# A change to a kernel

A Trainium2 kernel in Tile for eight cores. Each change is traced through the code before it is run; then its result is given, and at the end why.

## The inputs

From the reference program:

~~~python
kernel_name = 'mk_seq_postln_d1_jaxref_r4_78abd4'
~~~

The reference program's inputs, by name, type and shape, before any split over the cores:

~~~text
L0_attn_x: bfloat16 [8, 1024, 256]
L0_attn_c_attn_w: bfloat16 [768, 256]
L0_attn_c_attn_b: bfloat16 [768]
L0_attn_q2l_w: bfloat16 [32, 16]
L0_attn_q2l_b: bfloat16 [32]
L0_attn_kv2l_w: bfloat16 [32, 16]
L0_attn_kv2l_b: bfloat16 [32]
L0_attn_l2o_w: bfloat16 [16, 32]
L0_attn_l2o_b: bfloat16 [16]
L0_attn_wqk_w: bfloat16 [32, 32]
L0_attn_wqk_b: bfloat16 [32]
L0_attn_cproj_w: bfloat16 [256, 256]
L0_attn_cproj_b: bfloat16 [256]
L0_ffn_gate_w: bfloat16 [256, 8]
L0_ffn_w1: bfloat16 [8, 256, 512]
L0_ffn_b1: bfloat16 [8, 512]
L0_ffn_ln1_g: bfloat16 [8, 512]
L0_ffn_ln1_b: bfloat16 [8, 512]
L0_ffn_w2: bfloat16 [8, 512, 256]
L0_ffn_b2: bfloat16 [8, 256]
L0_ffn_ln_g: bfloat16 [256]
L0_ffn_ln_b: bfloat16 [256]
~~~

## The kernel

This version passes the check below. Parts that the changes do not touch are left out, as marked.

~~~python
import ml_dtypes
import numpy as np
import concourse.bass as bass
import concourse.tile as tile
from concourse.libnrt import ArmIdentity
from concourse.replica_groups import get_dma_mask_from_physical
from concourse import mybir
BF = mybir.dt.bfloat16
F32 = mybir.dt.float32
U32 = mybir.dt.uint32
ALU = mybir.AluOpType
ACTF = mybir.ActivationFunctionType
AX = mybir.AxisListType
T, C, H, HD, L = 1024, 256, 16, 16, 32
NT = 8
E, DH = 8, 512
# ... lines 17 to 19 left out
VW = 17
CHUNKS = (((0, 1, 2, 3, 4, 5), 384), ((6, 7), 128))
# ... lines 22 to 29 left out
def _tables():
# ... lines 31 to 42 left out
    sel = np.zeros((128, 8, 128), np.float32)
# ... lines 44 to 48 left out
    on = np.ones((128, 128), np.float32)
# ... lines 50 to 60 left out
def kernel(tc, ins, outs):
    nc = tc.nc
    out = outs[0]
    V, S, PE, G, SY = nc.vector, nc.scalar, nc.tensor, nc.gpsimd, nc.sync
    g = lambda n: (lambda t: t[tuple(slice(None) for _ in t.shape)])(ins["L0_" + n])
# ... lines 66 to 70 left out
    with ExitStack() as st:
        cst = st.enter_context(tc.sbuf_pool(name="cst", bufs=1))
        wk = st.enter_context(tc.sbuf_pool(name="wk", bufs=2))
        pp = st.enter_context(tc.sbuf_pool(name="pp", bufs=6))
        ps_s = st.enter_context(tc.psum_pool(name="ps_s", bufs=3))
        ps_o = st.enter_context(tc.psum_pool(name="ps_o", bufs=1))
        ps_m = st.enter_context(tc.psum_pool(name="ps_m", bufs=2))
        ps_u = st.enter_context(tc.psum_pool(name="ps_u", bufs=2))
        pools = {"m": ps_m, "u": ps_u, "s": ps_s, "o": ps_o}
        rot = [0]
        def mps(shape, dt=F32, name="m", tag="m"):
# ... lines 82 to 87 stand in the diff
        tab = cst.tile([128, NS], BF, name="tab")
        def carve(cols, tag):
            whole = cst.tile([128, cols], BF, name=tag, tag=tag)
            at = [0]
            def take(shape):
# ... lines 93 to 95 left out
                assert at[0] <= cols
                if len(shape) == 3:
                    ap = ap.rearrange("p (a b) -> p a b", a=shape[1])
                elif len(shape) == 5:
# ... lines 100 to 104 left out
        cw = early([128, 6, C])
        SY.dma_start(out=tab[:], in_=small_d[:, :])
        SY.dma_start(out=cw[:], in_=g("attn_c_attn_w").rearrange("(c p) k -> p c k", p=128))
        SY.dma_start(out=xt[:, 0:2, :], in_=xsrc[:, 0:2, :])
# ... lines 109 to 112 left out
        S.dma_start(out=q2l[:], in_=g("attn_q2l_w")[:, :])
        S.dma_start(out=kv2l[:], in_=g("attn_kv2l_w")[:, :])
        S.dma_start(out=l2o[:], in_=g("attn_l2o_w")[:, :])
        S.dma_start(out=wqk[:], in_=g("attn_wqk_w")[:, :])
        cs = early([128, 2, T])
        S.dma_start(out=cs[:], in_=cs_d[:, :, :])
# ... lines 119 to 125 left out
        SY.dma_start(out=xt[:, 2:4, :], in_=xsrc[:, 2:4, :])
        cpw = cst.tile([128, 2, C], BF, name="cpw")
        SY.dma_start(out=cpw[:], in_=g("attn_cproj_w").rearrange("(c p) k -> p c k", p=128))
# ... lines 129 to 139 left out
        SY.dma_start(out=w1[:], in_=g("ffn_w1")[0].rearrange("(c p) h -> p c h", p=128))
        SY.dma_start(out=g1[:], in_=g("ffn_ln1_g")[0].partition_broadcast(128))
        SY.dma_start(out=b1[:], in_=g("ffn_b1"))
        be1r = cst.tile([8, DH], BF, name="be1r")
        b2b = cst.tile([128, E, C], BF, name="b2b")
        S.dma_start(out=be1r[:], in_=g("ffn_ln1_b"))
        SY.dma_start(out=xt[:, 4:8, :], in_=xsrc[:, 4:8, :])
        SY.dma_start(out=gf[:], in_=g("ffn_ln_g").partition_broadcast(128))
        SY.dma_start(out=bfi[:], in_=g("ffn_ln_b").partition_broadcast(128))
        SY.dma_start(out=b2b[:].rearrange("p e c -> p (e c)"), in_=g("ffn_b2").flatten().partition_broadcast(128))
# ... lines 150 to 165 left out
        for c, (ch, cap) in enumerate(CHUNKS):
# ... lines 167 to 170 left out
        for d, (ch, cap) in zip(xsd, CHUNKS):
            SY.dma_start(out=d[0:8 * cap, :].flatten().rearrange("(n p f) -> p n f", p=128, f=512), in_=zero[:].unsqueeze(1).to_broadcast([128, cap // 32, 512]))
        for e in range(E):
            SY.dma_start(out=w2[:, e], in_=g("ffn_w2")[e].rearrange("(c p) d -> p c d", p=128))
        def blockdiag(src_rep, n, w, mask, name):
            t = cst.tile([128, n, w], BF, name=name)
            V.tensor_tensor(out=t[:], in0=src_rep.unsqueeze(1).to_broadcast([128, n, w]),
                            in1=mask.unsqueeze(2).to_broadcast([128, n, w]), op=ALU.mult)
            return t
        def rep_transpose(src, rows_, width, reps, name):
            r = wk.tile([rows_, reps, width], BF, name="rp" + name, tag="rp")
            V.tensor_copy(out=r[:], in_=src.unsqueeze(1).to_broadcast([rows_, reps, width]))
            p = mps([reps * width, rows_], BF, name="rt" + name, tag="any")
            PE.transpose(p[:], r[:].rearrange("p a b -> p (a b)"), ident[0:rows_, 0:rows_])
            return p, r
        xT = early([128, 2, T])
        kT = cst.tile([128, 4, T], BF, name="kT", tag="kT")
        qzb = [(early if k == 0 else lambda sh: cst.tile(sh, BF, name="qz%d" % k))([128, 4, 2, 4, 128]) for k in range(4)]
        va = cst.tile([128, NT, H, VW], BF, name="va")
        for k in range(4):
            (V if k == 0 else G).memset(qzb[k][:].rearrange("p a b c d -> p (a b c d)").bitcast(U32), 0)
        V.memset(va[:, :, :, 16:17], 1.0)
        def xpose(t0, n, tag):
            ts = slice(t0 * 128, t0 * 128 + n * 128)
            for ic in range(2):
# ... lines 196 to 202 stand in the diff
        pk, kvrep = rep_transpose(kv2l[:], 32, 16, 8, "k")
        bdk = blockdiag(pk[:], 8, 32, m16, "bdk")
        pr = mps([32, 16], tag="any")
        PE.matmul(pr[:], lhsT=RT[0:32, :], rhs=kv2l[:], start=True, stop=True)
        kv2lR = cst.tile([32, 16], BF, name="kv2lR")
        V.tensor_copy(out=kv2lR[:], in_=pr[:])
# ... lines 209 to 211 left out
        for nm, bd, rc0 in (("q", bdq, 0), ("k", bdk, 2), ("r", bdkR, 2)):
            A[nm] = early([128, 2, 512])
            for ic in range(2):
                pa = mps([128, 512], name="pa", tag="any")
                for rc in range(2):
                    PE.matmul(pa[:, rc * 256:rc * 256 + 256], lhsT=cw[:, rc0 + rc, ic * 128:ic * 128 + 128],
                              rhs=bd[:].rearrange("p a b -> p (a b)"), start=True, stop=True, skip_group_check=True)
                S.copy(out=A[nm][:, ic, :], in_=pa[:])
# ... lines 220 to 222 left out
        pwr = mps([128, 128], tag="any")
        PE.matmul(pwr[:], lhsT=Rbd, rhs=wbd2, start=True, stop=True)
        wbdR = cst.tile([128, 128], BF, name="wbdR")
        V.tensor_copy(out=wbdR[:], in_=pwr[:])
        bias = cst.tile([128, 3, 4], F32, name="bias")
        for which, bd, rc0, colk in ((0, bdq, 0, 0), (1, bdk, 2, 1), (2, bdkR, 2, 1)):
            pb = mps([128, 4], tag="any")
            bd2 = bd[:].rearrange("p a b -> p (a b)")
            if which == 2:
                prb = mps([32, 1], tag="any")
# ... lines 233 to 244 left out
        pbw = mps([128, 1], tag="any")
        PE.matmul(pbw[:], lhsT=rep4[0:32, :], rhs=colb[:, 2:3], start=True, stop=True)
        V.tensor_copy(out=bwq[:], in_=pbw[:])
        pl = mps([32, 16], BF, tag="any")
        PE.transpose(pl[:], l2o[:], ident[0:16, 0:16])
        l2oT = cst.tile([32, 16], BF, name="l2oT")
        V.tensor_copy(out=l2oT[:], in_=pl[:])
        l2oTr = cst.tile([32, 8, 16], BF, name="l2oTr")
        V.tensor_copy(out=l2oTr[:], in_=l2oT[:].unsqueeze(1).to_broadcast([32, 8, 16]))
        kvrep2 = cst.tile([32, 8, 16], BF, name="kvrep2")
        V.tensor_copy(out=kvrep2[:], in_=kv2l[:].unsqueeze(1).to_broadcast([32, 8, 16]))
        pM = mps([128, 16], tag="any")
# ... lines 257 to 260 left out
        for ic in range(2):
            pa = mps([128, 256], name="pa", tag="any")
            for rc in range(2):
                PE.matmul(pa[:, rc * 128:rc * 128 + 128], lhsT=cw[:, 4 + rc, ic * 128:ic * 128 + 128], rhs=bdM2,
                          start=True, stop=True, skip_group_check=True)
            S.copy(out=Mv[:, ic, :], in_=pa[:])
        def project_gen(t0, n, tag, early_):
            N = n * 128
            ts = slice(t0 * 128, t0 * 128 + N)
            for grp in range(4):
                gs = slice(grp * 128, grp * 128 + 128)
                kr = {}
                for nm in ("q", "k", "r"):
                    p = mps([128, N], tag=tag)
                    for ic in range(2):
                        PE.matmul(p[:], lhsT=A[nm][:, ic, gs], rhs=xT[:, ic, ts], start=(ic == 0), stop=(ic == 1))
# ... lines 277 to 288 stand in the diff
                G.tensor_tensor(out=kT[:, grp, ts], in0=kr["kc"][:], in1=kr["kr"][:], op=ALU.add)
                pf = mps([128, N], tag=tag)
                PE.matmul(pf[:], lhsT=wbd2, rhs=kr["qc"][:], start=True, stop=False)
                PE.matmul(pf[:], lhsT=wbdR[:], rhs=kr["qs"][:], start=False, stop=True)
                qf = wk.tile([128, N], BF, name="qf", tag="qf")
                if early_:
                    S.activation(out=qf[:], in_=pf[:], func=ACTF.Identity, bias=bwq[:, 0:1])
                else:
                    V.tensor_scalar(out=qf[:], in0=pf[:], scalar1=bwq[:, 0:1], scalar2=None, op0=ALU.add)
                for pr in range(n // 2):
# ... lines 299 to 305 stand in the diff
                yield
            for k in range(n):
# ... lines 308 to 314 stand in the diff
        def prep_expert():
            wmine = earlyw([128, 1408])
            wc = earlyw([128, 2, DH])
            b1p = cst.tile([128, DH], BF, name="b1p")
            V.memset(b1p[:], 0.0)
            for k in range(3):
                src = b1[:] if k == 2 else w1[:, k, :]
                n = 1 if k == 2 else 128
                dst = b1p[0:1, :] if k == 2 else wc[:, k, :]
                sm = wk.tile([128, 1], F32, name="sm", tag="sm")
                V.tensor_reduce(out=sm[0:n], in_=src, op=ALU.add, axis=AX.X)
# ... lines 326 to 332 stand in the diff
            wp = earlyw([128, 2, DH])
# ... lines 334 to 346 stand in the diff
            for hc in range(4):
                PE.matmul(pG[:, 2, :], lhsT=wpT[:, hc, 128:256], rhs=wpT[:, hc, 128:256],
                          start=False, stop=(hc == 3), skip_group_check=True)
            S.mul(out=wmine[:, 1024:1152], in_=pG[:, 0, :], mul=1.0 / DH)
            S.mul(out=wmine[:, 1152:1280], in_=pG[:, 1, :], mul=2.0 / DH)
            S.mul(out=wmine[:, 1280:1408], in_=pG[:, 2, :], mul=1.0 / DH)
            wall = cst.tile([128, 8, 1408], BF, name="wall")
            with tc.collective(replica_groups=[list(range(8))], shared_outs=[wall[:]], sems=1) as cc:
                (recv,) = cc.sems
                cc.remote_dma_broadcast_einops(wall[:], wmine[:], remote_sem=recv, repeat="R p f -> S p R f")
                cc.wait_inc(recv, 16, acquire=[wall[:]])
            return wall
        x1 = cst.tile([128, NT, C], F32, name="x1")
        ebase = cst.tile([128, 1], F32, name="ebase")
        V.memset(ebase[:], float(np.e))
        iota8 = cst.tile([128, 8], F32, name="iota8")
        G.iota(iota8[:], pattern=[[1, 8]], base=0, channel_multiplier=0, allow_small_or_imprecise_dtypes=True)
        wgt = cst.tile([128, NT, 2], F32, name="wgt")
        fis = cst.tile([128, NT, 2], F32, name="fis")
        ohs = cst.tile([128, NT, 2, 8], F32, name="ohs")
        rls = cst.tile([128, NT, H], F32, name="rls")
        slots = cst.tile([128, NT, 2], U32, name="slots")
        runs = cst.tile([128, len(CHUNKS), 8], BF, name="runs")
        V.memset(runs[:], 0.0)
        pgs = mps([128, E], tag="any")
# ... lines 372 to 374 left out
        V.tensor_copy(out=gsum[:], in_=pgs[:])
        def rstd(var, n, name):
            ve = wk.tile([128, n], F32, name="ve" + name, tag="ve" + name)
            V.tensor_scalar(out=ve[:], in0=var, scalar1=EPS, scalar2=None, op0=ALU.add)
            rs = wk.tile([128, n], F32, name="rs" + name, tag="rs" + name)
            G.tensor_tensor(out=rs[:], in0=ve[:], in1=neghalf[:].to_broadcast([128, n]), op=ALU.pow)
            return rs
        def layernorm_stats(src, name):
# ... lines 383 to 386 left out
            return mv, rstd(mv[:, 1:2], 1, name)
        def attention(i, part=slice(None), O=None):
            with tc.high_priority():
                return attention_(i, part, O)
        def attention_(i, part, O):
            first = O is None
            if first:
                O = ps_o.tile([128, H * VW], F32, name="O", tag="o")
            order = [i] + list(range(i))
            for j in order[part]:
                for grp in range(4):
# ... lines 398 to 401 left out
                    S.activation(out=P[:], in_=ps[:].rearrange("p (a b) -> p a b", a=4), func=ACTF.Exp, scale=SCALE)
                    if j == i:
                        G.affine_select(out=P[:], in_=P[:], pattern=[[0, 4], [1, 128]], compare_op=ALU.is_ge,
                                        fill=0.0, base=0, channel_multiplier=-1)
                    for k in range(4):
                        h = 4 * grp + k
                        PE.matmul(O[:, h * VW:h * VW + VW], lhsT=P[:, k, :], rhs=va[:, j, h, :],
# ... lines 409 to 416 stand in the diff
                V.reciprocal(out=rl, in_=O3[:, :, 16])
                y = wk.tile([128, H, HD], BF, name="y", tag="y")
                V.tensor_tensor(out=y[:], in0=O3[:, :, 0:16], in1=rl.unsqueeze(2).to_broadcast([128, H, HD]), op=ALU.mult)
            y2 = y[:].rearrange("p h d -> p (h d)")
            pt = mps([128, 2, 128], BF)
            for fc in range(2):
                PE.transpose(pt[:, fc, :], y2[:, fc * 128:fc * 128 + 128], ident)
            yT = wk.tile([128, 2, 128], BF, name="yT", tag="yT")
            V.tensor_copy(out=yT[:], in_=pt[:])
            pz = mps([128, C])
            for fc in range(2):
                PE.matmul(pz[:], lhsT=yT[:, fc, :], rhs=cpT[:, fc, :], start=(fc == 0), stop=(fc == 1))
            xc = wk.tile([128, C], F32, name="xc", tag="xc")
            G.tensor_tensor(out=xc[:], in0=xt[:, i, :], in1=crow[:], op=ALU.add)
            r = wk.tile([128, C], F32, name="r", tag="r")
# ... lines 432 to 438 stand in the diff
            pt2 = mps([128, 2, 2, 128], BF)
# ... lines 440 to 446 stand in the diff
                for fc in range(2):
                    PE.matmul(pg[:, 0:8], lhsT=xhT[:, lo, fc, :], rhs=gw[:, fc, :], start=(lo + fc == 0), stop=(lo + fc == 2), skip_group_check=True)
            lg = wk.tile([128, E], F32, name="lg", tag="lg")
            V.tensor_tensor(out=lg[:], in0=pg[:, 0:8], in1=gsum[:], op=ALU.subtract)
# ... lines 451 to 454 left out
            fi = fis[:, i, :]
            V.tensor_copy(out=fi, in_=i8[:, 0:2])
            for k in range(2):
                V.tensor_scalar(out=ohs[:, i, k, :], in0=iota8[:], scalar1=fi[:, k:k + 1], scalar2=None, op0=ALU.is_equal)
# ... lines 459 to 463 left out
            V.tensor_scalar(out=dn[:], in0=ex[:], scalar1=1.0, scalar2=None, op0=ALU.add)
            V.reciprocal(out=wgt[:, i, 0:1], in_=dn[:])
            V.tensor_tensor(out=wgt[:, i, 1:2], in0=ex[:], in1=wgt[:, i, 0:1], op=ALU.mult)
            ci = [c for c, ch in enumerate(CHUNKS) if i in ch[0]][0]
            oh = wk.tile([128, E], BF, name="oh", tag="oh")
            V.tensor_tensor(out=oh[:], in0=ohs[:, i, 0, :], in1=ohs[:, i, 1, :], op=ALU.add)
# ... lines 470 to 477 stand in the diff
                for k in range(2):
                    gm = wall[:, 2 * ep + k, 1024:1408].rearrange("p (a b) -> p a b", a=3)
                    PE.matmul(pu[:, k, 0, :], lhsT=gm[:, 0, :], rhs=xhT[:, 0, 0, :], start=(k == 0), stop=True, skip_group_check=True)
                    PE.matmul(pu[:, k, 1, :], lhsT=gm[:, 1, :], rhs=xhT[:, 0, 0, :], start=False, stop=False, skip_group_check=True)
                    PE.matmul(pu[:, k, 1, :], lhsT=gm[:, 2, :], rhs=xhT[:, 0, 1, :], start=False, stop=True, skip_group_check=True)
                prod = wk.tile([128, 2, 2, 128], BF, name="prod", tag="prod")
                V.tensor_tensor(out=prod[:], in0=pu[:], in1=xhT[:, 0].unsqueeze(1).to_broadcast([128, 2, 2, 128]), op=ALU.mult)
                for k in range(2):
                    for fc in range(2):
                        PE.matmul(pu[:, k, 0, 0:1], lhsT=prod[:, k, fc, :], rhs=ones[:, 0:1],
                                  start=(k + fc == 0), stop=(fc == 1), skip_group_check=True)
# ... lines 489 to 511 stand in the diff
                sc = G.indirect_dma_start(out=xsd[ci][:], out_offset=bass.IndirectOffsetOnAxis(ap=slots[:, i, k:k + 1], axis=0),
                                          in_=xs[:], in_offset=None, oob_is_err=False)
                if i != CHUNKS[ci][0][0] or k:
                    tc.declare_no_dep(sc.ins, group="sc%d" % ci, reason="the scatters write distinct rows")
                tc.add_to_no_dep_group("sc%d" % ci, sc.ins)
        def experts(ci, wall, ptag):
            ch, cap = CHUNKS[ci]
            ns = cap // 128
            for e in range(E):
                xg = wk.tile([128, ns, C], BF, name="xg", tag="xg", bufs=3)
                SY.dma_start(out=xg[:], in_=xsd[ci][e * cap:e * cap + cap, :].rearrange("(s p) c -> p s c", p=128))
                pt = mps([128, 2, ns, 128], BF, tag=ptag)
                for q in range(ns):
                    for fc in range(2):
                        PE.transpose(pt[:, fc, q, :], xg[:, q, fc * 128:fc * 128 + 128], ident)
                xgT = wk.tile([128, 2, cap], BF, name="xgT", tag="xgT")
                V.tensor_copy(out=xgT[:], in_=pt[:].rearrange("p f s c -> p f (s c)"))
                a = wk.tile([128, 4, cap], BF, name="a", tag="a")
                for hc in range(4):
                    ph = ps_s.tile([128, 512], F32, name="ph", tag="s")
                    for fc in range(2):
                        PE.matmul(ph[:, 0:cap], lhsT=wall[:, e, fc * DH + hc * 128:fc * DH + hc * 128 + 128],
                                  rhs=xgT[:, fc, :], start=(fc == 0), stop=(fc == 1))
                    S.activation(out=a[:, hc, :], in_=ph[:, 0:cap], func=ACTF.Gelu, bias=be1c[:, hc, e:e + 1])
                yo = wk.tile([128, ns, C], BF, name="yo", tag="yo")
                for q in range(ns):
                    py = mps([128, C], name="py")
                    for hc in range(4):
                        PE.matmul(py[:], lhsT=a[:, hc, q * 128:q * 128 + 128], rhs=w2[:, e, hc, :], start=(hc == 0), stop=(hc == 3))
                    V.tensor_tensor(out=yo[:, q, :], in0=py[:], in1=b2b[:, e, :], op=ALU.add)
                SY.dma_start(out=yd[ci][e * cap:e * cap + cap, :].rearrange("(s p) c -> p s c", p=128), in_=yo[:])
        mines = [cst.tile([128, len(ch), C], BF, name="mine%d" % c) for c, (ch, cap) in enumerate(CHUNKS)]
        everys = [cst.tile([128, 8, len(ch) * C], BF, name="every%d" % c, tag="big%d" % (c + 1)) for c, (ch, cap) in enumerate(CHUNKS)]
        def rstd_pair(mv, name):
            ve = wk.tile([128, 2], F32, name="ve" + name, tag="ve" + name)
            V.tensor_scalar(out=ve[:], in0=mv[:, :, 1], scalar1=EPS, scalar2=None, op0=ALU.add)
            rs = wk.tile([128, 2], F32, name="rs" + name, tag="rs" + name)
            G.tensor_tensor(out=rs[:], in0=ve[:], in1=neghalf[:].to_broadcast([128, 2]), op=ALU.pow)
            return rs
        def stats_pair(mv, h, src, name):
# ... lines 552 to 560 stand in the diff
                for h in range(2):
                    t = ch[q + h]
                    ys = []
                    for k in range(2):
                        yk = wk.tile([128, C], BF, name="yk", tag="yk%d" % k, bufs=3)
                        G.indirect_dma_start(out=yk[:], out_offset=None, in_=yd[ci][:],
                                             in_offset=bass.IndirectOffsetOnAxis(ap=slots[:, t, k:k + 1], axis=0))
                        ys.append(yk)
                    acc = wk.tile([128, C], F32, name="acc", tag=("qc", "qs")[h])
                    V.scalar_tensor_tensor(out=acc[:], in0=ys[0][:], scalar=wgt[:, t, 0:1], in1=x1[:, t, :], op0=ALU.mult, op1=ALU.add)
                    V.scalar_tensor_tensor(out=acc[:], in0=ys[1][:], scalar=wgt[:, t, 1:2], in1=acc[:], op0=ALU.mult, op1=ALU.add)
                    stats_pair(mvf, h, acc[:], "f")
                    accs.append(acc)
                rs = rstd_pair(mvf, "f")
                for h in range(2):
                    t = ch[q + h]
                    n1 = wk.tile([128, C], F32, name="n1", tag=("kc", "kr")[h])
                    V.scalar_tensor_tensor(out=n1[:], in0=accs[h][:], scalar=mvf[:, h, 0:1], in1=gf[:], op0=ALU.subtract, op1=ALU.mult)
                    V.scalar_tensor_tensor(out=n1[:], in0=n1[:], scalar=rs[:, h:h + 1], in1=x1b[t][:], op0=ALU.mult, op1=ALU.add)
                    stats_pair(mvg, h, n1[:], "g")
                    n1s.append(n1)
                rs = rstd_pair(mvg, "g")
                nm = wk.tile([128, 2], F32, name="nm", tag="nm")
                V.scalar_tensor_tensor(out=nm[:], in0=mvg[:, :, 0], scalar=-1.0, in1=rs[:], op0=ALU.mult, op1=ALU.mult)
                for h in range(2):
                    S.activation(out=mines[ci][:, q + h, :], in_=n1s[h][:], func=ACTF.Identity, scale=rs[:, h:h + 1], bias=nm[:, h:h + 1])
        def values_flag():
            ok = wk.tile([128, NT * H], F32, name="ok", tag="qc")
            rl2 = rls[:].rearrange("p a b -> p (a b)")
            V.tensor_scalar(out=ok[:], in0=rl2, scalar1=1.0 / L_MAX, scalar2=None, op0=ALU.is_ge)
            V.scalar_tensor_tensor(out=ok[:], in0=rl2, scalar=1.0 / L_MIN, in1=ok[:], op0=ALU.is_le, op1=ALU.mult)
            okp = wk.tile([128, 1], F32, name="okp", tag="okp")
            V.tensor_reduce(out=okp[:], in_=ok[:], op=ALU.min, axis=AX.X)
            okb = wk.tile([128, 1], BF, name="okb", tag="okb")
            V.tensor_copy(out=okb[:], in_=okp[:])
            pf = mps([128, 8 * len(CHUNKS) + 8], name="pflag")
            PE.matmul(pf[:, 8:], lhsT=ones, rhs=runs[:].rearrange("p a b -> p (a b)"), start=True, stop=True, skip_group_check=True)
            PE.matmul(pf[:, 0:1], lhsT=ones, rhs=okb[:], start=False, stop=True, skip_group_check=True)
            fl = wk.tile([128, 1 + len(CHUNKS)], F32, name="fl", tag="fl")
            V.tensor_scalar(out=fl[:, 0:1], in0=pf[:, 0:1], scalar1=127.5, scalar2=None, op0=ALU.is_lt)
            for c, (ch, cap) in enumerate(CHUNKS):
                mx = wk.tile([128, 1], F32, name="mx", tag="mx")
                V.tensor_reduce(out=mx[:], in_=pf[:, 8 + 8 * c:16 + 8 * c], op=ALU.max, axis=AX.X)
                V.tensor_scalar(out=fl[:, c + 1:c + 2], in0=mx[:], scalar1=cap + 0.5, scalar2=None, op0=ALU.is_gt)
            fi_ = cst.tile([128, 1], mybir.dt.int32, name="flagi")
            V.tensor_reduce(out=fi_[:], in_=fl[:], op=ALU.max, axis=AX.X)
            return nc.values_load(fi_[0:1, 0:1], min_val=0, max_val=1)
        def attention_true(i):
            O = ps_o.tile([128, H * VW], F32, name="Ot", tag="o")
            first = True
            nb_ = (i + 4) // 4
            for h in range(H):
# ... lines 613 to 615 left out
                for b in range(nb_):
                    n = min(4, i + 1 - 4 * b) * 128
                    sp = mps([128, n], name="sp", tag="s")
# ... lines 619 to 623 left out
                    V.tensor_reduce(out=m2[:, b:b + 1], in_=sp[:], op=ALU.max, axis=AX.X)
                    sb.append((sp, n))
                nm = wk.tile([128, 1], F32, name="nmx", tag="nmx")
                V.tensor_reduce(out=nm[:], in_=m2[:, 0:nb_], op=ALU.max, axis=AX.X)
                V.tensor_scalar(out=nm[:], in0=nm[:], scalar1=-SCALE, scalar2=None, op0=ALU.mult)
                for b, (sp, n) in enumerate(sb):
                    pq_ = pp.tile([128, 4, 128], BF, name="Pq", tag="P")
                    S.activation(out=pq_[:].rearrange("p a b -> p (a b)")[:, 0:n], in_=sp[:], func=ACTF.Exp, scale=SCALE, bias=nm[:, 0:1])
                    pT_ = mps([128, 4, 128], BF, name="pTt")
# ... lines 633 to 636 left out
                    for k in range(n // 128):
                        j = 4 * b + k
                        PE.matmul(O[:, h * VW:h * VW + VW], lhsT=P[:, k, :], rhs=va[:, j, h, :], start=first, stop=(j == i), skip_group_check=True)
                        first = False
            return O
        def dense(i, wall):
# ... lines 643 to 649 stand in the diff
                xs = wk.tile([128, C], BF, name="xsd", tag="xs0")
                V.tensor_scalar(out=xs[:], in0=xh[:], scalar1=r8[:, e:e + 1], scalar2=None, op0=ALU.mult)
                pt = mps([128, 2, 128], BF, tag="u")
                for fc in range(2):
                    PE.transpose(pt[:, fc, :], xs[:, fc * 128:fc * 128 + 128], ident)
                xsT = wk.tile([128, 2, 128], BF, name="xsT", tag="yT")
                V.tensor_copy(out=xsT[:], in_=pt[:])
                a = pp.tile([128, 4, 128], BF, name="ad", tag="P")
                for hc in range(4):
                    ph = mps([128, 128], name="phd", tag="s")
                    for fc in range(2):
                        PE.matmul(ph[:], lhsT=wall[:, e, fc * DH + hc * 128:fc * DH + hc * 128 + 128], rhs=xsT[:, fc, :],
                                  start=(fc == 0), stop=(fc == 1))
                    S.activation(out=a[:, hc, :], in_=ph[:], func=ACTF.Gelu, bias=be1c[:, hc, e:e + 1])
                py = mps([128, C], name="pyd")
                for hc in range(4):
                    PE.matmul(py[:], lhsT=a[:, hc, :], rhs=w2[:, e, hc, :], start=(hc == 0), stop=(hc == 3))
                yo = wk.tile([128, C], BF, name="yod", tag="xs1")
                V.tensor_tensor(out=yo[:], in0=py[:], in1=b2b[:, e, :], op=ALU.add)
                SY.dma_start(out=yd[ci][8 * cap + e * full + loc:8 * cap + e * full + loc + 128, :], in_=yo[:])
            row = wk.tile([128, 2], F32, name="rowd", tag="far")
            V.tensor_scalar(out=row[:], in0=fis[:, i, :], scalar1=float(full), scalar2=float(8 * cap + loc), op0=ALU.mult, op1=ALU.add)
            V.tensor_scalar(out=slots[:, i, :], in0=row[:], scalar1=pidx[:, 0:1], scalar2=None, op0=ALU.add)
        negtri = cst.tile([128, 128], BF, name="negtri")
        V.tensor_scalar(out=negtri[:], in0=tri, scalar1=-1e30, scalar2=None, op0=ALU.mult)
        pidx = cst.tile([128, 1], F32, name="pidx")
        G.iota(pidx[:], pattern=[[0, 1]], base=0, channel_multiplier=1, allow_small_or_imprecise_dtypes=True)
        NARM = 128
        phys_of = {int(ArmIdentity(k, n=NARM).logical): k for k in range(NARM)}
# ... lines 679 to 711 stand in the diff
            PE.matmul(pcy[:, rc:rc + 1], lhsT=rep16[:].rearrange("p a b -> p (a b)"), rhs=colb[0:16, 3:4], start=False, stop=True, skip_group_check=True)
        cy = cst.tile([128, 2], F32, name="cy")
        V.tensor_copy(out=cy[:], in_=pcy[:])
        cyb = cst.tile([128, 2, 128], BF, name="cyb")
# ... lines 716 to 726 stand in the diff
        crow = cst.tile([128, C], F32, name="crow")
# ... lines 728 to 742 stand in the diff
        post_a(3, O)
        post_b(0, wall)
        O = attention(4)
        post_b(1, wall)
        post_a(4, O)
        post_b(2, wall)
        O = attention(5)
        post_b(3, wall)
        post_a(5, O)
        post_b(4, wall)
        O = attention(6)
        post_b(5, wall)
        post_a(6, O)
# ... lines 756 to 776 stand in the diff
~~~

## The check

Each version is built for the chip and then run in the instruction-level simulator with its race detector on. The run must end, and the outputs must be finite and agree with the reference within bounds. A version can fail by a data race, a semaphore race, a deadlock, NaN or inf, wrong values, a read of memory that it has not written, or a refusal by the build. The simulator fills memory that was never written with NaN and refuses most reads of bytes that still belong to an earlier tile. Tile gives a tile its slot at its first write; tiles of one tag take their slots in the order in which the code first writes them, while other ready work may be reordered; a deadlock over slots is found when the kernel is built. The race detector takes semaphore waits and drains, with what follows from them, as order. Queue order serves between TensorE's matmuls and transposes, except in the row-tile case below; on another engine it does not order a compute instruction's write after an earlier compute instruction's read, whatever the distance. It also counts as data races, when nothing orders them, two engines on one PSUM bank and 32-partition quadrant, reads included; two matmuls from different row tiles of one tiling mode into one bank and quadrant; and two Pool instructions in which different Q7 cores both read or both write the same 16 partitions, the cores being counted from each operand's start partition. A wait on an engine's compute instruction covers its earlier compute instructions. Most reads of SBUF or PSUM bytes last written under another tensor's name are refused, padding included.

## Change 1, to the kernel above

~~~diff
--- before.py
+++ after.py
@@ -82,6 +82,9 @@
             if tag == "any":
                 rot[0] += 1
                 tag = "musmuso"[rot[0] % 7]
+            elif tag == "mu":
+                rot[0] += 1
+                tag = "mu"[rot[0] % 2]
             return pools[tag].tile(shape, dt, name=name, tag=tag)
         xt = cst.tile([128, NT, C], BF, name="xt")
         xsrc = g("attn_x")[0].rearrange("(t p) c -> p t c", p=128)
@@ -196,7 +199,7 @@
                 p = mps([128, n * 128], BF, tag=tag)
                 for k in range(n):
                     PE.transpose(p[:, k * 128:k * 128 + 128], xt[:, t0 + k, ic * 128:ic * 128 + 128], ident)
-                (S.copy if tag == "any" else V.tensor_copy)(out=xT[:, ic, ts], in_=p[:])
+                S.copy(out=xT[:, ic, ts], in_=p[:])
         xpose(0, 2, "any")
         pq, _ = rep_transpose(q2l[:], 32, 16, 8, "q")
         bdq = blockdiag(pq[:], 8, 32, m16, "bdq")
@@ -277,12 +280,12 @@
                     bi = {"q": 0, "k": 1, "r": 2}[nm]
                     bcol = bias[:, bi, grp:grp + 1]
                     outs_ = {"q": ((0, "qc"), (1, "qs")), "k": ((0, "kc"),), "r": ((1, "kr"),)}[nm]
-                    if early_:
+                    if early_ == 3 or (early_ == 1 and nm == "q"):
                         eb = wk.tile([128, N], BF, name="eb" + nm, tag="eb" + nm)
                         S.activation(out=eb[:], in_=p[:], func=ACTF.Identity, bias=bcol)
                     for ci, tn in outs_:
                         kr[tn] = wk.tile([128, N], BF, name=tn, tag=tn)
-                        if early_:
+                        if early_ == 3 or (early_ == 1 and nm == "q"):
                             V.tensor_tensor(out=kr[tn][:], in0=eb[:], in1=cs[:, ci, ts], op=ALU.mult)
                         else:
                             V.scalar_tensor_tensor(out=kr[tn][:], in0=p[:], scalar=bcol, in1=cs[:, ci, ts], op0=ALU.add, op1=ALU.mult)
@@ -299,7 +302,7 @@
                     for r in range(4):
                         dst = qzb[(t0 // 2 + pr) % 4][32 * r:32 * r + 32, grp, :, r, :]
                         src = qf[32 * r:32 * r + 32, pr * 256:pr * 256 + 256].rearrange("p (a b) -> p a b", a=2)
-                        if early_:
+                        if early_ == 3:
                             V.tensor_copy(out=dst, in_=src)
                         else:
                             SY.dma_start(out=dst, in_=src)
@@ -308,7 +311,7 @@
                 p = mps([128, 256], tag=tag)
                 for ic in range(2):
                     PE.matmul(p[:], lhsT=xT[:, ic, (t0 + k) * 128:(t0 + k + 1) * 128], rhs=Mv[:, ic, :], start=(ic == 0), stop=(ic == 1))
-                (S.copy if early_ else V.tensor_copy)(out=va[:, t0 + k, :, 0:16], in_=p[:].rearrange("p (h d) -> p h d", h=H))
+                (S.copy if early_ == 3 else V.tensor_copy)(out=va[:, t0 + k, :, 0:16], in_=p[:].rearrange("p (h d) -> p h d", h=H))
         def project(*a):
             for _ in project_gen(*a):
                 pass
@@ -326,7 +329,7 @@
                 mn = wk.tile([128, 1], F32, name="mn", tag="mn")
                 V.tensor_scalar(out=mn[0:n], in0=sm[0:n], scalar1=1.0 / DH, scalar2=None, op0=ALU.mult)
                 V.tensor_scalar(out=dst, in0=src, scalar1=mn[0:n, 0:1], scalar2=None, op0=ALU.subtract)
-            pr_ = mps([128, DH], tag="any")
+            pr_ = mps([128, DH], tag="mu")
             PE.matmul(pr_[:], lhsT=ones256, rhs=wc[:, 0, :], start=True, stop=False)
             PE.matmul(pr_[:], lhsT=ones256, rhs=wc[:, 1, :], start=False, stop=False)
             PE.matmul(pr_[:], lhsT=neg0, rhs=b1p[:], start=False, stop=True)
@@ -334,13 +337,13 @@
             for k in range(2):
                 V.scalar_tensor_tensor(out=wp[:, k, :], in0=pr_[:], scalar=-1.0, in1=wc[:, k, :], op0=ALU.mult, op1=ALU.add)
                 G.tensor_tensor(out=wmine[:, k * DH:k * DH + DH], in0=wp[:, k, :], in1=g1[:], op=ALU.mult)
-            pT = mps([128, 4, C], BF, name="pT", tag="any")
+            pT = mps([128, 4, C], BF, name="pT", tag="mu")
             for hc in range(4):
                 for k in range(2):
                     PE.transpose(pT[:, hc, k * 128:k * 128 + 128], wp[:, k, hc * 128:hc * 128 + 128], ident)
             wpT = earlyw([128, 4, C])
             S.copy(out=wpT[:], in_=pT[:])
-            pG = mps([128, 3, 128], tag="any")
+            pG = mps([128, 3, 128], tag="mu")
             for hc in range(4):
                 PE.matmul(pG[:, 0:2, :].rearrange("p a b -> p (a b)"), lhsT=wpT[:, hc, 0:128], rhs=wpT[:, hc, :],
                           start=(hc == 0), stop=(hc == 3), skip_group_check=True)
@@ -409,8 +412,8 @@
                                   start=first, stop=(j == order[-1]), skip_group_check=True)
                         first = False
             return O
-        xhs, xhTs, pvss = {}, {}, {}
-        def post_a(i, O):
+        xhs, xhTs = {}, {}
+        def post_a(i, O, slow=False):
             O3 = O[:].rearrange("p (h d) -> p h d", h=H)
             with tc.high_priority():
                 rl = rls[:, i, :]
@@ -432,7 +435,7 @@
             V.tensor_tensor(out=r[:], in0=pz[:], in1=xc[:], op=ALU.add)
             mv, rs = layernorm_stats(r[:], "a")
             V.tensor_scalar(out=x1[:, i, :], in0=r[:], scalar1=mv[:, 0:1], scalar2=rs[:, 0:1], op0=ALU.subtract, op1=ALU.mult)
-            xh = xhs[i] = wk.tile([128, C], BF, name="xh", tag="xh", bufs=3)
+            xh = xhs[i] = wk.tile([128, C], BF, name="xhd", tag="yo") if slow else wk.tile([128, C], BF, name="xh", tag="xh", bufs=3)
             V.tensor_scalar(out=xh[:], in0=x1[:, i, :], scalar1=1.0, scalar2=None, op0=ALU.add)
             xlo = wk.tile([128, C], BF, name="xlo", tag="xlo")
             V.scalar_tensor_tensor(out=xlo[:], in0=x1[:, i, :], scalar=1.0, in1=xh[:], op0=ALU.add, op1=ALU.subtract)
@@ -440,7 +443,7 @@
             for fc in range(2):
                 PE.transpose(pt2[:, 0, fc, :], xh[:, fc * 128:fc * 128 + 128], ident)
                 PE.transpose(pt2[:, 1, fc, :], xlo[:, fc * 128:fc * 128 + 128], ident)
-            xhT = xhTs[i] = wk.tile([128, 2, 2, 128], BF, name="xhT", tag="xhT", bufs=3)
+            xhT = xhTs[i] = wk.tile([128, 2, 2, 128], BF, name="xhTd", tag="xg", bufs=3) if slow else wk.tile([128, 2, 2, 128], BF, name="xhT", tag="xhT", bufs=3)
             V.tensor_copy(out=xhT[:], in_=pt2[:])
             pg = mps([128, 16], name="pg")
             for lo in range(2):
@@ -470,8 +473,19 @@
             PE.matmul(pg[:, 8:16], lhsT=tri, rhs=oh[:], start=False, stop=False, skip_group_check=True)
             PE.matmul(pg[:, 8:16], lhsT=ones, rhs=runs[:, ci, :], start=False, stop=True, skip_group_check=True)
             V.tensor_tensor(out=runs[:, ci, :], in0=runs[:, ci, :], in1=oh[:], op=ALU.add)
-            pvs = pvss[i] = wk.tile([128, 16], F32, name="pvs", tag="pvs", bufs=3)
-            V.tensor_copy(out=pvs[:, 8:16], in_=pg[:, 8:16])
+            full, cap = 128 * len(CHUNKS[ci][0]), CHUNKS[ci][1]
+            psl = wk.tile([128, 2, 8], F32, name="psl", tag="psl")
+            V.tensor_tensor(out=psl[:], in0=pg[:, 8:16].unsqueeze(1).to_broadcast([128, 2, 8]), in1=ohs[:, i], op=ALU.mult)
+            pos = wk.tile([128, 2], F32, name="pos", tag="pos")
+            V.tensor_reduce(out=pos[:], in_=psl[:], op=ALU.add, axis=AX.X)
+            fi = fis[:, i, :]
+            far = wk.tile([128, 2], F32, name="far", tag="far")
+            V.tensor_scalar(out=far[:], in0=fi, scalar1=float(full - 2 * cap), scalar2=float(7 * cap), op0=ALU.mult, op1=ALU.add)
+            V.scalar_tensor_tensor(out=far[:], in0=pos[:], scalar=float(cap), in1=far[:], op0=ALU.is_ge, op1=ALU.mult)
+            near = wk.tile([128, 2], F32, name="near", tag="near")
+            V.scalar_tensor_tensor(out=near[:], in0=fi, scalar=float(cap), in1=pos[:], op0=ALU.mult, op1=ALU.add)
+            slot = slots[:, i, :]
+            V.tensor_tensor(out=slot, in0=near[:], in1=far[:], op=ALU.add)
         def expert_var(xhT, pvs, wall):
             for ep in range(4):
                 pu = mps([128, 2, 2, 128], name="pu", tag="u")
@@ -489,23 +503,14 @@
                 V.tensor_copy(out=pvs[:, 2 * ep:2 * ep + 2], in_=pu[:, :, 0, 0])
         def post_b(i, wall):
             ci = [c for c, ch in enumerate(CHUNKS) if i in ch[0]][0]
-            full, cap = 128 * len(CHUNKS[ci][0]), CHUNKS[ci][1]
-            xh, xhT, pvs = xhs[i], xhTs[i], pvss[i]
+            xh, xhT = xhs[i], xhTs[i]
+            pvs = wk.tile([128, 8], F32, name="pvs", tag="pvs")
             expert_var(xhT, pvs, wall)
-            sel = wk.tile([128, 2, 2, 8], F32, name="sel", tag="sel")
-            V.tensor_tensor(out=sel[:], in0=pvs[:].rearrange("p (a b) -> p a b", a=2).unsqueeze(1).to_broadcast([128, 2, 2, 8]),
-                            in1=ohs[:, i].unsqueeze(2).to_broadcast([128, 2, 2, 8]), op=ALU.mult)
-            vs = wk.tile([128, 2, 2], F32, name="vs", tag="vs")
+            sel = wk.tile([128, 2, 8], F32, name="sel", tag="sel")
+            V.tensor_tensor(out=sel[:], in0=pvs[:].unsqueeze(1).to_broadcast([128, 2, 8]), in1=ohs[:, i], op=ALU.mult)
+            vs = wk.tile([128, 2], F32, name="vs", tag="vs")
             V.tensor_reduce(out=vs[:], in_=sel[:], op=ALU.add, axis=AX.X)
-            pos, fi = vs[:, :, 1], fis[:, i, :]
-            far = wk.tile([128, 2], F32, name="far", tag="far")
-            V.tensor_scalar(out=far[:], in0=fi, scalar1=float(full - 2 * cap), scalar2=float(7 * cap), op0=ALU.mult, op1=ALU.add)
-            V.scalar_tensor_tensor(out=far[:], in0=pos, scalar=float(cap), in1=far[:], op0=ALU.is_ge, op1=ALU.mult)
-            near = wk.tile([128, 2], F32, name="near", tag="near")
-            V.scalar_tensor_tensor(out=near[:], in0=fi, scalar=float(cap), in1=pos, op0=ALU.mult, op1=ALU.add)
-            slot = slots[:, i, :]
-            V.tensor_tensor(out=slot, in0=near[:], in1=far[:], op=ALU.add)
-            rse = rstd(vs[:, :, 0], 2, "e")
+            rse = rstd(vs[:], 2, "e")
             for k in range(2):
                 xs = wk.tile([128, C], BF, name="xs", tag="xs%d" % k)
                 V.tensor_scalar(out=xs[:], in0=xh[:], scalar1=rse[:, k:k + 1], scalar2=None, op0=ALU.mult)
@@ -552,9 +557,9 @@
             stt = wk.tile([128, 6], F32, name="st" + name, tag="st" + name)
             V.bn_stats(out=stt[:], in_=src)
             V.bn_aggr(out=mv[:, h, :], in_=stt[:])
-        def combine(ci):
+        def combine(ci, q):
             ch = CHUNKS[ci][0]
-            for q in range(0, len(ch), 2):
+            if True:
                 mvf = wk.tile([128, 2, 2], F32, name="mvf", tag="mvf")
                 mvg = wk.tile([128, 2, 2], F32, name="mvg", tag="mvg")
                 accs, n1s = [], []
@@ -643,7 +648,8 @@
             ci = [c for c, ch in enumerate(CHUNKS) if i in ch[0]][0]
             ch, cap = CHUNKS[ci]
             full, loc = 128 * len(ch), 128 * (i - ch[0])
-            xh, xhT, pvs = xhs[i], xhTs[i], pvss[i]
+            xh, xhT = xhs[i], xhTs[i]
+            pvs = wk.tile([128, 8], F32, name="pvs", tag="pvs")
             expert_var(xhT, pvs, wall)
             r8 = rstd(pvs[:, 0:8], 8, "d")
             for e in range(E):
@@ -679,33 +685,35 @@
         def root_of(arm):
             root = phys_of[int(arm.logical) - int(arm.logical) % 8]
             return ArmIdentity(root, n=NARM).pa, get_dma_mask_from_physical(int(arm), root)
-        def send(cc, ci):
+        def send(cc, ci, q, sem):
             ev = everys[ci]
-            recv = cc.sems[ci]
+            recv = cc.sems[sem]
+            cols = slice(q * C, (q + 2) * C)
             for arm in tc.SwitchCoreId([mybir.EngineType.Pool], n=NARM):
                 rank = int(arm.logical) % 8
                 pa, mask = root_of(arm)
-                cc.remote_dma(ev[:, rank, :], mines[ci][:].rearrange("p t c -> p (t c)"), remote_sem=recv,
+                cc.remote_dma(ev[:, rank, cols], mines[ci][:, q:q + 2, :].rearrange("p t c -> p (t c)"), remote_sem=recv,
                               pid=pa.pnc, routing_id=pa.rid, dma_engine_mask=mask)
                 if rank == 0:
                     base = int(arm.logical)
                     total = sum(bin(get_dma_mask_from_physical(phys_of[base + r], int(arm))).count("1") for r in range(8))
-                    cc.wait_inc(recv, total, acquire=[ev[:]])
-        def store(ci):
+                    cc.wait_inc(recv, total, acquire=[ev[:, :, cols]])
+        def store(ci, q):
             ch, cap = CHUNKS[ci]
             ev = everys[ci]
+            t0 = ch[q]
             for arm in tc.SwitchCoreId([mybir.EngineType.SP], n=NARM):
                 if int(arm.logical) % 8 == 0:
                     for r in range(8):
-                        SY.dma_start(out=out[r][ch[0] * 128:(ch[-1] + 1) * 128, :].rearrange("(t p) c -> p t c", p=128),
-                                     in_=ev[:, r, :].rearrange("p (t c) -> p t c", t=len(ch)))
-        project(0, 2, "any", True)
-        xpose(2, 2, "any")
-        wall = prep_expert()
-        project(2, 2, "any", True)
+                        SY.dma_start(out=out[r][t0 * 128:t0 * 128 + 256, :].rearrange("(t p) c -> p t c", p=128),
+                                     in_=ev[:, r, q * C:(q + 2) * C].rearrange("p (t c) -> p t c", t=2))
+        project(0, 2, "any", 3)
+        attn0 = attention(0)
+        xpose(2, 2, "mu")
+        project(2, 2, "mu", 3)
         rep16 = cst.tile([16, 8, 16], BF, name="rep16")
         V.tensor_copy(out=rep16[:], in_=ident[0:16, 0:16].unsqueeze(1).to_broadcast([16, 8, 16]))
-        pcy = mps([128, 2], tag="any")
+        pcy = mps([128, 2], tag="mu")
         for rc in range(2):
             PE.matmul(pcy[:, rc:rc + 1], lhsT=bdM2, rhs=cb[:, 4 + rc:5 + rc], start=True, stop=False, skip_group_check=True)
             PE.matmul(pcy[:, rc:rc + 1], lhsT=l2oTr[:].rearrange("p a b -> p (a b)"), rhs=colb[:, 1:2], start=False, stop=False, skip_group_check=True)
@@ -716,11 +724,11 @@
         V.tensor_copy(out=cyb[:], in_=cy[:].unsqueeze(2).to_broadcast([128, 2, 128]))
         cpT = cst.tile([128, 2, C], BF, name="cpT")
         for ic in range(2):
-            pt = mps([128, C], BF, tag="any")
+            pt = mps([128, C], BF, tag="mu")
             for oc in range(2):
                 PE.transpose(pt[:, oc * 128:oc * 128 + 128], cpw[:, oc, ic * 128:ic * 128 + 128], ident)
             V.tensor_copy(out=cpT[:, ic, :], in_=pt[:])
-        pcr = mps([128, C], tag="any")
+        pcr = mps([128, C], tag="mu")
         PE.matmul(pcr[:], lhsT=cyb[:, 0, :], rhs=cpT[:, 0, :], start=True, stop=False)
         PE.matmul(pcr[:], lhsT=cyb[:, 1, :], rhs=cpT[:, 1, :], start=False, stop=False)
         PE.matmul(pcr[:], lhsT=sel0, rhs=rows[:], start=False, stop=True)
@@ -728,15 +736,15 @@
         V.tensor_copy(out=crow[:], in_=pcr[:])
         be1c = cst.tile([128, 4, 8], F32, name="be1c")
         for hc in range(4):
-            pbe = mps([128, 8], BF, tag="any")
+            pbe = mps([128, 8], BF, tag="mu")
             PE.transpose(pbe[:], be1r[:, hc * 128:hc * 128 + 128], ident[0:8, 0:8])
             V.tensor_copy(out=be1c[:, hc, :], in_=pbe[:])
-        O0 = attention(0)
-        post_a(0, O0)
-        O = attention(1)
+        attn1 = attention(1)
+        post_a(0, attn0)
+        wall = prep_expert()
         xpose(4, 4, "u")
-        project(4, 4, "u", False)
-        post_a(1, O)
+        project(4, 4, "u", 1)
+        post_a(1, attn1)
         O = attention(2)
         post_a(2, O)
         O = attention(3)
@@ -756,21 +764,25 @@
         O = attention(7)
         post_b(6, wall)
         post_a(7, O)
+        fb = values_flag()
+        with tc.If(fb != 0):
+            keep = xhs[7], xhTs[7]
+            for i in range(NT):
+                post_a(i, attention_true(i), True)
+                dense(i, wall)
+            xhs[7], xhTs[7] = keep
         post_b(7, wall)
         experts(0, wall, "o")
-        fb = values_flag()
-        with tc.If(fb != 0):
-            for i in range(NT):
-                post_a(i, attention_true(i))
-                dense(i, wall)
         x1b = [wk.tile([128, C], F32, name="x1b", tag=("ebq", "ebk", "ebr", "qf")[t % 4]) for t in range(NT)]
         for t in range(NT):
             G.tensor_tensor(out=x1b[t][:], in0=x1[:, t, :], in1=bfi[:], op=ALU.add)
         experts(1, wall, "u")
-        combine(0)
-        with tc.collective(replica_groups=[list(range(8))], shared_outs=[ev[:] for ev in everys], sems=2) as cc:
-            send(cc, 0)
-            combine(1)
-            send(cc, 1)
-        store(0)
-        store(1)
+        pairs = [(ci, q) for ci, (ch, cap) in enumerate(CHUNKS) for q in range(0, len(ch), 2)]
+        combine(*pairs[0])
+        with tc.collective(replica_groups=[list(range(8))], shared_outs=[ev[:] for ev in everys], sems=len(pairs)) as cc:
+            for n, (ci, q) in enumerate(pairs):
+                send(cc, ci, q, n)
+                if n + 1 < len(pairs):
+                    combine(*pairs[n + 1])
+        for ci, q in pairs:
+            store(ci, q)
~~~

### Trace

1. Hunks in order.
 - `mps` gains tag "mu", alternating pools m and u.
 - `xpose` always copies by `S.copy`.
 - `project_gen` splits `early_` into 3 and 1.
 - `prep_expert` takes "mu" banks.
 - `post_a` gains `slow`, with `xhd` on tag "yo" and `xhTd` on "xg", and now computes `slots`.
 - `post_b` and `dense` allocate `pvs` [128, 8]; `sel` and `vs` shrink.
 - `combine`, `send` and `store` work per pair (ci, q), with four semaphores.
 - The driver starts `attention(0)` early, puts `attention(1)` before `post_a(0)`, and moves `prep_expert` later.
 - The flag and `If` move before `post_b(7)`.

2. "mu" banks. "mu"[rot % 2] gives m or u, each with 2 buffers. `pr_` is 512 F32 = 2048 B, `pT` is 4·256 BF = 2048 B, and `pG` is 1536 B, so each fits one bank. Pools still total 3+1+2+2 = 8 banks. Could a remaining "any" land on "o" while `attn0` lives? After `attention(0)` the driver uses only "mu", "u", "m" and "s", so no.

3. `O` has one buffer, and `attn1 = attention(1)` is written before `post_a(0, attn0)`. Is that a cycle? `attn1`'s first matmul waits for the release of `attn0`, whose readers are `V.reciprocal(out=rl, in_=O3[:, :, 16])` and the multiply into `y`. Those need only `attn0`, `rls` and the first `y` slot. `attention(1)` makes 2·4 = 8 `P` tiles in 6 slots and stalls, but `post_a(0)` takes no `P`, `s` or second `o` slot. Its `m` tiles follow `pcr` and `pbe` tiles, which depend on loads and earlier work only. Tag "o" is first written in the order attn0, attn1, matching the code. Ready work may be reordered, so the two reads run and the slot frees. No cycle.

4. `xh` and `xhT` have 3 buffers. Tiles 0, 1, 2, 3 are written before `post_b(0, wall)`. `xh` 3 waits for `post_b(0)`, which needs `pu` on "u" (earlier users are `xpose(4, 4, "u")`, `project` and "mu" tiles), `wall`, `slots` 0, and tags prod, pvs, sel, vs, xs. None waits on `post_a(3)`. `wall` comes from `prep_expert`, traced before. In the middle, `post_a(4)` follows `post_b(1)`, leaving 2, 3, 4 live. At the end, `post_a(7)` follows `post_b(6)`; it is fine.

5. Names before use. `attention(0)` needs `kT`, `va` and `qzb[0]` for tile 0, from `project(0, 2, "any", 3)`, plus the ones column and the zeros of `qzb[0]`, both memset earlier. `post_a(0)` needs `cpT` and `crow`, both written above it. `wall` is bound before the first `post_b`, and `be1c` before `experts`.

6. `project(4, 4, "u", 1)`. N = 512. `eb` is made only when nm is "q", and the multiply reads it under the same condition; "k" and "r" go through `scalar_tensor_tensor` with one PSUM input. `eb` is 1024 B on tag ebq, which `x1b` ([128, 256] F32 = 1024 B) already sizes. `early_ == 3` is false, so the zero-padded queries go by `SY.dma_start` from SBUF to `qzb[2]` and `qzb[3]` ((2+0)%4, (2+1)%4). Both were memset whole. `project(2, 2, "mu", 3)` writes `qzb[1]`.

7. `post_a` slots. `psl` multiplies `pg[:, 8:16]`, broadcast to [128, 2, 8], by `ohs[:, i]` of the same shape. The Trainium skill's PSUM page allows a VectorE instruction one PSUM tensor input; `ohs` is in SBUF. Reducing the last axis gives `pos` [128, 2]. `far` and `near` use the old formula. For fi = 2, pos = 5, cap = 384: near = 773, far = 0. `pg`'s final accumulation precedes the read, and Tile tracks that dependency. The bank's first matmul starts with cleared bits and columns 8:16 then overwrite, so no stale sum enters.

8. `pvs` [128, 8] is filled by `expert_var`: ep = 0 writes columns 0:2, ep = 3 writes 6:8. All 8 are written before `sel` reads. `sel` [128, 2, 8] reduces to `vs` [128, 2], and `rstd(vs[:], 2, "e")` matches.

9. The `If` before `post_b(7)`. `values_flag` reads `runs` and `rls`, both finished by `post_a(7)`; `post_b` writes neither. Inside, does the fallback evict tile 7's `xh`? It uses `xhd` (512 B in "yo", 1536 B) and `xhTd` (1024 B in "xg", 1536 B, bufs=3), so tag xh is untouched and `keep` restores the handles. If the branch is skipped, `slots[:, 7]` holds `post_a`'s values and `xg`/`yo` are first truly written in `experts`. If taken, `post_b(7)` scatters to dense-region rows; `dense` already wrote `yd` rows that `experts` (rows below 8·cap) does not overwrite. The size of `xsd` is left out, but the scatter carries `oob_is_err=False`.

10. Scatter group. `sc1` holds tiles 6 and 7; `experts(1)` reads `xsd[1]` after both. `experts(0)` follows the tile 0–5 scatters.

11. Pairs are (0,0), (0,2), (0,4), (1,0). `send` n uses `cc.sems[n]`, so can one wait be met by another pair's increments? Each semaphore has one remote DMA per core and one wait for the sum of eight masks; the semaphores are distinct. Source `mines[ci][:, q:q + 2, :]` is 512 columns; destination `ev[:, rank, cols]` with cols 0:512, 512:1024, 1024:1536 is disjoint per pair. Core 0's Pool waits for pair n while the other cores need nothing from it but its ready signal to send, so no cycle appears. `combine` n+1 writes other columns of `mines`.

12. `store`: for (0, 4), t0 = 4, rows 512:768, columns 1024:1536. For (1, 0), t0 = 6, rows 768:1024. The four cover 0:1024. Each read lies inside its acquired range on rank 0 only.

13. Early storage. `everys` shares tags big1 and big2, probably with the carved early buffers (lines left out). The moved `prep_expert` takes the same pieces, and all its uses precede the first `send`.

14. Weighing. No fault was found. The riskiest access is `attn1`'s first write into the single "o" bank; the reads of `attn0` in `post_a(0)`, which depend on nothing of `attention(1)`, close it. Next is the partial `acquire=[ev[:, :, cols]]`, closed by `cols` matching `store`'s slice. The forecast is a pass, with residual doubt about slot scheduling and the builder's handling of four semaphores.

Verdict before the run: it passes the check (chance of passing: 79 in 100).

### Result

The version passed the check.

## Why change 1 passed

A near version read memory that it had not written, or went out of bounds:

~~~text
concourse.bass_interp.WorkerFailure: Worker process crashed during simulation: 1 (exit code 1), 2 (exit code 1), 3 (exit code 1), 4 (exit code 1), 5 (exit code 1), 6 (exit code 1), 7 (exit code 1), 8 (exit code 1)
Worker 1 raised RuntimeError: Attempt to read data for sbuf tensor xhT_9321 (id: 1655) accessed memory that's potentially conflicting with
- xhT_2726 (line 446, id: 487)
(The other workers' errors are in this exception's `raised`, and on stderr.)
~~~

From that version to this one:

~~~diff
--- before.py
+++ after.py
@@ -414,5 +414,5 @@
             return O
         xhs, xhTs = {}, {}
-        def post_a(i, O):
+        def post_a(i, O, slow=False):
             O3 = O[:].rearrange("p (h d) -> p h d", h=H)
             with tc.high_priority():
@@ -436,5 +436,5 @@
             mv, rs = layernorm_stats(r[:], "a")
             V.tensor_scalar(out=x1[:, i, :], in0=r[:], scalar1=mv[:, 0:1], scalar2=rs[:, 0:1], op0=ALU.subtract, op1=ALU.mult)
-            xh = xhs[i] = wk.tile([128, C], BF, name="xh", tag="xh", bufs=3)
+            xh = xhs[i] = wk.tile([128, C], BF, name="xhd", tag="yo") if slow else wk.tile([128, C], BF, name="xh", tag="xh", bufs=3)
             V.tensor_scalar(out=xh[:], in0=x1[:, i, :], scalar1=1.0, scalar2=None, op0=ALU.add)
             xlo = wk.tile([128, C], BF, name="xlo", tag="xlo")
@@ -444,5 +444,5 @@
                 PE.transpose(pt2[:, 0, fc, :], xh[:, fc * 128:fc * 128 + 128], ident)
                 PE.transpose(pt2[:, 1, fc, :], xlo[:, fc * 128:fc * 128 + 128], ident)
-            xhT = xhTs[i] = wk.tile([128, 2, 2, 128], BF, name="xhT", tag="xhT", bufs=3)
+            xhT = xhTs[i] = wk.tile([128, 2, 2, 128], BF, name="xhTd", tag="xg", bufs=3) if slow else wk.tile([128, 2, 2, 128], BF, name="xhT", tag="xhT", bufs=3)
             V.tensor_copy(out=xhT[:], in_=pt2[:])
             pg = mps([128, 16], name="pg")
@@ -767,7 +767,9 @@
         fb = values_flag()
         with tc.If(fb != 0):
+            keep = xhs[7], xhTs[7]
             for i in range(NT):
-                post_a(i, attention_true(i))
+                post_a(i, attention_true(i), True)
                 dense(i, wall)
+            xhs[7], xhTs[7] = keep
         post_b(7, wall)
         experts(0, wall, "o")
~~~

The riskiest place is tile 7 around the fallback, because `tc.If(fb != 0)` now stands before `post_b(7, wall)`. The body is always traced, so in the near version `post_a(7, ...)` inside the `If` rebinds `xhTs[7]` to a new tile of tag "xhT". `post_b(7, wall)` then reads that tile, whose only writer, `V.tensor_copy(out=xhT[:], in_=pt2[:])`, is in the arm. The tag has `bufs=3`, so the arm's tiles reuse slots of the earlier ones.

The message fits an arm not taken: a read under `xhT_9321` met memory of `xhT_2726`, likely a tile from before the `If`. The names do not state which tile is which.

In the passing version `keep = xhs[7], xhTs[7]` and `xhs[7], xhTs[7] = keep` return the tiles written by the ordinary `post_a(7, O)`. With `slow`, the arm's tiles use tags "yo" and "xg", so they need no slots of tags "xh" and "xhT" beside tile 7's. The handles without separate tags: not run; the arm's eight tiles of each tag would then share its three slots with a tile that `post_b(7)` still reads, and whether that builds is not shown. `xh` has the same shape of hazard, though the message names only `xhT`.

The rule, from the message and the stated check: most reads of SBUF or PSUM bytes last written under another tile's name are refused.

On a chip. No chip run of this version is shown, and a pass in the simulator leaves that open.

The trace in hindsight. Step 9 decided it: it asked "Does the fallback evict tile 7's `xh`?" and closed with the separate tags and `keep`. It did not spell out the skipped-arm read that broke the near version, and step 14 ranked the `O` bank as riskiest instead.

Step 11 is false in "Core 0's Pool waits for pair n": `cc.wait_inc` executes nothing by default, and later accesses to `acquire=[ev[:, :, cols]]` wait. Its finding of no cycle stands. Step 2's "uses only" leaves out tag "o", which `attention(1)` and `experts(0, wall, "o")` take later; no "any" tile follows `attention(0)`, so its answer stands.

Step 13 guessed ("probably") on left-out lines, and step 9's scatter into dense-region rows rests on the unprinted size of `xsd`. The pass settles the slot scheduling and the four semaphores in the simulator; the taken arm is not shown to have run.

To carry over. When a conditional block that traces the same tile-making function is moved ahead of a later reader, check which tile the Python handle names after the block and whether that tile is written when the arm is skipped. Check too that the arm's tags have slots enough beside those of tiles still to be read.
